# A change to a kernel

A Trainium2 kernel in raw Bass. Each change is traced through the code before it is run; then its result is given, and at the end why.

## The inputs

The reference program's inputs, by name, type and shape:

~~~text
L0_attn_u: float32 [4, 1024, 256]
L0_attn_log_neg_real: float32 [64]
L0_attn_imag: float32 [64]
L0_attn_B_mat: float32 [64, 256]
L0_attn_C_mat: float32 [256, 64]
L0_attn_D: float32 [256]
L0_attn_gamma: float32 [256]
L0_attn_beta: float32 [256]
L0_ffn_gate_w: float32 [64, 256]
L0_ffn_gate_bias: float32 [64]
L0_ffn_eg_w: float32 [64, 128, 256]
L0_ffn_eu_w: float32 [64, 128, 256]
L0_ffn_ed_w: float32 [64, 256, 128]
L0_ffn_sg_w: float32 [256, 256]
L0_ffn_su_w: float32 [256, 256]
L0_ffn_sd_w: float32 [256, 256]
L1_attn_Wq: float32 [256, 1024]
L1_attn_bq: float32 [1024]
L1_attn_Wk: float32 [256, 1024]
L1_attn_bk: float32 [1024]
L1_attn_Wv: float32 [256, 1024]
L1_attn_bv: float32 [1024]
L1_attn_Wo: float32 [1024, 256]
L1_attn_bo: float32 [256]
L1_ffn_w_gate: int32 [768, 256]
L1_ffn_w_up: int32 [768, 256]
L1_ffn_w_down: int32 [256, 768]
~~~

## The kernel

This version passes the check below. Parts that the changes do not touch are left out, as marked.

~~~python
import math
from contextlib import ExitStack
import concourse.bass as bass
from concourse import mybir
ALU = mybir.AluOpType
ACT = mybir.ActivationFunctionType
AX = mybir.AxisListType
F32 = mybir.dt.float32
BF16 = mybir.dt.bfloat16
I32 = mybir.dt.int32
P = 128
BATCH, SEQ, D = 4, 1024, 256
# ... lines 13 to 23 left out
H, C = 16, 64
HC = H * C
# ... lines 26 to 32 left out
def view(ap, dims, offset=0):
    return bass.AP(tensor=ap.tensor, offset=ap.offset + offset, ap=[list(ap.ap[0])] + [list(d) for d in dims])
def wait(eng, sem, value):
    if isinstance(value, int) and value <= 0:
        return
    eng.wait_ge(sem, value)
def settle(eng, sem):
    eng.sem_inc(sem, 1)
class Chain:
    def __init__(self, eng, sem):
        self.eng, self.sem, self.n = eng, sem, 0
    def __call__(self, ins):
        self.mark(ins)
        self.join()
    def mark(self, ins):
        self.n += 1
        ins.then_inc(self.sem, 1)
# ... lines 50 to 54 left out
    def sb(self, name, shape, dt=F32):
        return self.ctx.enter_context(self.nc.sbuf_tensor(f"{self.tag}_{name}", shape, dt))
# ... lines 57 to 62 left out
def make_constants(nc, a, k):
    k.ident = a.sb("ident", [P, P])
# ... lines 65 to 71 left out
    with nc.Block() as block:
        @block.gpsimd
        def _(pool):
            c = Chain(pool, s)
            c.mark(nc.gpsimd.memset(k.ident[:], 0.0))
# ... lines 77 to 82 left out
            c.mark(nc.gpsimd.affine_select(out=k.ident[:], in_=k.ident[:], compare_op=ALU.not_equal, fill=1.0,
# ... lines 84 to 101 left out
def normalise_and_route(nc, k, io, scratch):
    with ExitStack() as ctx:
# ... lines 104 to 124 left out
        turned, evacuated, logit_done, score_done, zeroed = (
            a.sem(s) for s in ("turned", "evac", "logit", "score", "zeroed"))
# ... lines 127 to 130 left out
        with nc.Block() as block:
            @block.sync
            def _(sp):
# ... lines 134 to 140 left out
                sp.wait_ge(zeroed, 1)
                fill = scratch["slot_x"].rearrange("(q p s) d -> q p (s d)", q=FILLS, p=P)
                for q in range(FILLS):
                    sp.dma_start(fill[q].rearrange("p (r n) -> p r n", n=ZERO_ROW),
                                 view(k.zeros[:], [[0, SLOTS * D // (FILLS * P * ZERO_ROW)], [1, ZERO_ROW]])
# ... lines 146 to 153 left out
                for dst, name in ((k.gamma, "gamma"), (k.beta, "beta")):
                    sp.dma_start(dst[:], io[name].partition_broadcast(P)).then_inc(k.ssm_in, 16)
# ... lines 156 to 159 left out
            def _(pool):
                nc.gpsimd.memset(k.zeros[:], 0.0).then_inc(zeroed, 1)
# ... lines 162 to 164 left out
                nc.gpsimd.memset(view(keep[:], [[E, QUARTER]]), 0.0).then_inc(masks, 1)
# ... lines 166 to 188 left out
            def _(pe):
                def score_tile(n):
                    pe.wait_ge(evacuated, n + 1)
                    q, i = divmod(n, QUARTER)
                    for c in range(DC):
                        ins = nc.tensor.matmul(logits[q][:, i, :], k.xnT[:, c, n * P:(n + 1) * P], gate_wT[:, c, :],
                                               start=(c == 0), stop=(c == DC - 1), skip_group_check=True)
                    ins.then_inc(logit_done, 1)
                pe.wait_ge(w_in, 32)
                for n in range(NT + 2):
                    if n < NT:
                        pe.wait_ge(xn_done, n + 1)
                        wait(pe, evacuated, n - 3)
                        for c in range(DC):
                            ins = nc.tensor.transpose(turn[n % 4][:, c, :], k.xn[:, n, c * P:(c + 1) * P], k.ident[:])
                        ins.then_inc(turned, 1)
# ... lines 205 to 214 left out
            def _(dve):
# ... lines 216 to 224 left out
                def normalise(q):
                    dve.wait_ge(pow_done, q + 1)
                    for n in range(q * QUARTER, (q + 1) * QUARTER):
                        v.tensor_scalar(k.xn[:, n, :], k.x[:, n, :], mv[:, n, 0:1], rstd[:, n:n + 1],
                                        ALU.subtract, ALU.mult).then_inc(xn_done, 1)
                def select(q):
                    sc, ms, cb = score[:, tiles(q), :], key[:, tiles(q), :], comb[:, tiles(q), :]
                    dve.wait_ge(score_done, q + 1)
                    c(v.tensor_tensor(sc, sc, view(gate_bias[:], [[0, QUARTER], [1, E]]), ALU.add))
                    c(v.tensor_reduce(gm[:], sc.rearrange("p n (g e) -> p n g e", g=GROUPS), AX.X, ALU.max))
                    other = view(gm[:], [[GROUPS, QUARTER], [0, GROUPS], [1, GROUPS]])
                    own = view(gm[:], [[GROUPS, QUARTER], [1, GROUPS], [0, GROUPS]])
                    a4 = view(cmpa[:], [[E, QUARTER], [GROUPS, GROUPS], [1, GROUPS]])
                    b4 = view(cmpb[:], [[E, QUARTER], [GROUPS, GROUPS], [1, GROUPS]])
                    c.mark(v.tensor_tensor(a4, other, own, ALU.is_gt))
                    c(v.tensor_tensor(b4, other, own, ALU.is_equal))
                    c(v.tensor_tensor(b4, b4, view(k.tri8[:], [[0, QUARTER], [GROUPS, GROUPS], [1, GROUPS]]), ALU.mult))
# ... lines 242 to 244 left out
                    c(v.tensor_tensor(view(ms, [[EG, QUARTER * GROUPS], [1, EG]]),
                                      view(sc, [[EG, QUARTER * GROUPS], [1, EG]]),
                                      view(rank[:], [[1, QUARTER * GROUPS], [0, EG]]), ALU.mult))
# ... lines 248 to 250 left out
                    thr = view(top8[:, tiles(q), :], [[8, QUARTER], [0, E]], TOPK - 1)
                    gt, eq = view(cmpa[:], [[E, QUARTER], [1, E]]), view(cmpb[:], [[E, QUARTER], [1, E]])
# ... lines 253 to 258 left out
                    c(v.tensor_tensor(cb, cb, view(small[:], [[1, QUARTER], [0, E]]), ALU.is_le))
# ... lines 260 to 266 left out
                    c(v.tensor_tensor(cb, cb, view(small[:], [[1, QUARTER], [0, E]]), ALU.mult))
# ... lines 268 to 287 left out
                c(v.tensor_tensor(base[:], ends[:], blocks[:], ALU.subtract))
                c(v.tensor_scalar(base[:], base[:], float(P), 1.0, ALU.mult, ALU.add))
                c(v.tensor_tensor(excl[:], excl[:], tot[:], ALU.subtract))
# ... lines 291 to 294 left out
                c(v.tensor_tensor(key[:], key[:], view(base[:], [[0, NT], [1, E]]), ALU.add))
# ... lines 296 to 305 left out
                for h in range(2):
                    v.tensor_scalar(diag[:, h, :], k.ident[:], bexp[:, h:h + 1], None, ALU.mult).then_inc(diag_done, 1)
# ... lines 308 to 311 left out
                for j in range(TOPK):
                    c(v.tensor_tensor(gt[:], key[:], view(top8[:], [[8, NT], [0, E]], j), ALU.is_equal))
# ... lines 314 to 316 left out
def recurrence_and_shared(nc, k, io, scratch):
    with ExitStack() as ctx:
# ... lines 319 to 342 left out
        with nc.Block() as block:
            W_ALL = 16 * 14
            @block.scalar
            def _(act):
                act.wait_ge(w_in, W_ALL)
                c = Chain(act, act_step)
                c(nc.scalar.activation(sv[:, 0:1], vec[:, 0:1], ACT.Exp))
                nc.scalar.activation(sv[:, 1:2], sv[:, 0:1], ACT.Exp, scale=-1.0).then_inc(e_done, 1)
# ... lines 351 to 373 left out
            def _(dve):
# ... lines 375 to 378 left out
                for h in range(DC):
                    v.tensor_scalar(diag[:, h, :], k.ident[:], skip[:, h:h + 1], None, ALU.mult).then_inc(diag_done, 1)
# ... lines 381 to 384 left out
                c(v.tensor_scalar(kk[:], kk[:], ROUND_MAGIC, None, ALU.subtract))
                for part in (TWO_PI_HI, TWO_PI_MID, TWO_PI_LO):
                    c(v.scalar_tensor_tensor(out=ang[:], in0=kk[:], scalar=-part, in1=ang[:], op0=ALU.mult, op1=ALU.add))
# ... lines 388 to 403 left out
                c(v.scalar_tensor_tensor(out=fr, in0=ni, scalar=w, in1=t0, op0=ALU.mult, op1=ALU.subtract))
# ... lines 405 to 412 left out
                c(v.scalar_tensor_tensor(out=be, in0=fi, scalar=k.top_half[:], in1=t0, op0=ALU.mult,
                                         op1=ALU.subtract))
                c.mark(v.memset(ct[:, 0:1], 1.0))
                c(v.memset(st[:, 0:1], 0.0))
                for m in range(LOG_SEQ):
# ... lines 418 to 420 left out
                    c(v.scalar_tensor_tensor(out=ct[:, hi], in0=ct[:, lo], scalar=cs[:, m:m + 1], in1=tmp[:, lo],
                                             op0=ALU.mult, op1=ALU.subtract))
# ... lines 423 to 465 left out
                for n in range(NT):
                    c.mark(v.tensor_scalar(xs[:, n, :], xs[:, n, :], mv[:, n, 0:1], rstd[:, n:n + 1],
                                           ALU.subtract, ALU.mult))
                c.join()
                c(v.tensor_tensor(xs[:], xs[:], view(gamma[:], [[0, NT], [1, D]]), ALU.mult))
                c(v.tensor_tensor(k.x[:], k.x[:], xs[:], ALU.add))
            @block.tensor
            def _(pe):
                pe.wait_ge(w_in, W_ALL)
                def states_in(b):
                    for h in range(HALF):
                        n = b * HALF + h
                        wait(pe, z_free, n - 1)
                        for c in range(DC):
                            ins = nc.tensor.matmul(z[h][:], bT[:, c, :], k.xnT[:, c, n * 512:(n + 1) * 512],
                                                   start=(c == 0), stop=(c == DC - 1))
                        ins.then_inc(z_done, 1)
                states_in(0)
                for b in range(BATCH):
# ... lines 485 to 488 left out
                    for j in range(8):
# ... lines 490 to 492 left out
                        for h in range(DC):
                            ins = nc.tensor.matmul(y[n % 2][:, h * P:(h + 1) * P], k.xnT[:, h, n * P:(n + 1) * P],
                                                   diag[:, h, :], start=False, stop=(h == DC - 1))
                        ins.then_inc(y_done, 1)
                def up(q):
                    for i in range(NSH):
                        n = q * NSH + i
                        wait(pe, sh_done, n)
                        for dst, w in ((ups, suT), (gps, sgT)):
                            for c in range(DC):
                                ins = nc.tensor.matmul(dst[:], w[:, c, i * P:(i + 1) * P],
                                                       k.xnT[:, c, q * 512:(q + 1) * 512],
                                                       start=(c == 0), stop=(c == DC - 1))
                        ins.then_inc(g_done, 1)
# ... lines 507 to 522 left out
def routed_experts(nc, k, io, scratch):
    RING = 8
    TURNS = SLOT_BLOCKS // RING
    with ExitStack() as ctx:
# ... lines 527 to 547 left out
        with nc.Block() as block:
# ... lines 549 to 556 left out
            def _(pe):
                def turn(j, i):
                    pe.wait_ge(x_in[j], i * 16 + 16)
                    wait(pe, xT_ready, done(i, j) - 2)
                    for c in range(DC):
                        ins = nc.tensor.transpose(tr[j % 2][:, c, :], xr[j][:, c * P:(c + 1) * P], k.ident[:])
                    ins.then_inc(turned, 1)
                def up(j, i):
# ... lines 565 to 567 left out
                    for s in range(2):
                        for c in range(DC):
                            ins = nc.tensor.matmul(gu[j % 2][:, s, :], w[j][:, (2 * s + c) * P:(2 * s + c + 1) * P],
                                                   xT[j][:, c, :], start=(c == 0), stop=(c == DC - 1))
                    ins.then_inc(gu_done, 1)
# ... lines 573 to 636 left out
def combine(nc, k, io, scratch):
    with ExitStack() as ctx:
        a = Alloc(nc, ctx, "cmb")
        RING, GROUP, LATE = 4, 8, 2
# ... lines 641 to 653 left out
        with nc.Block() as block:
# ... lines 655 to 672 left out
            def _(dve):
                v = nc.vector
                c = Chain(dve, dve_step)
                def weights():
# ... lines 677 to 681 left out
                    c.mark(v.memset(k.keep_max[:], 0.0))
                    c.mark(v.memset(k.keep_min[:], 0.0))
                    c.mark(v.memset(k.part_rows[:], 0.0))
                    c(v.tensor_copy(parts, rest[:]))
                    c.mark(v.memset(k.keep_max[:, :, 0], -3.0e38))
                    c.mark(v.memset(k.keep_min[:, :, 0], 3.0e38))
                    for row in (0, 64, 96):
                        c.mark(v.memset(k.part_rows[row:row + 1, :], 1.0))
                    c(v.tensor_tensor(rest[:], rest[:], parts, ALU.subtract))
                    c(v.tensor_copy(parts[64:128, :], rest[64:128, :]))
                    c(v.tensor_tensor(rest[64:128, :], rest[64:128, :], parts[64:128, :], ALU.subtract))
                    c(v.tensor_copy(parts[96:128, :], rest[96:128, :]))
                def normalise(g):
                    dve.wait_ge(pow_done, g + 1)
                    for n in range(g * GROUP, (g + 1) * GROUP):
                        v.tensor_scalar(k.xn[:, n, :], k.x[:, n, :], mv[:, n, 0:1], rstd[:, n:n + 1],
                                        ALU.subtract, ALU.mult).then_inc(xn_done, 1)
                    dve.wait_ge(xn_done, (g + 1) * GROUP)
                    dve.wait_ge(bo_in, 16)
                    v.tensor_tensor(k.x[:, members(g), :], k.x[:, members(g), :],
                                    view(bo[:], [[0, GROUP], [1, D]]), ALU.add).then_inc(x2_done, 1)
                for n in range(NT):
                    dve.wait_ge(y_in[n % RING], 16 * TOPK * (n // RING + 1))
                    for j in range(TOPK):
                        ins = v.scalar_tensor_tensor(out=k.x[:, n, :], in0=y[n % RING][:, j, :],
                                                     scalar=k.choice_w[:, j, n:n + 1], in1=k.x[:, n, :],
                                                     op0=ALU.mult, op1=ALU.add)
                        if j < TOPK - 1:
                            c(ins)
                    ins.then_inc(summed, 1)
                    dve.wait_ge(summed, n + 1)
                    c.mark(v.bn_stats(stats[:, n, :], k.x[:, n, :]))
                    if n % GROUP == GROUP - 1:
                        c.join()
                        for i in range(n + 1 - GROUP, n + 1):
                            v.bn_aggr(mv[:, i, :], stats[:, i, :]).then_inc(moments, 1)
                    if n >= GROUP + LATE and (n - LATE) % GROUP == 0:
                        normalise((n - LATE) // GROUP - 1)
                    if n == NT // 2 - 1:
                        weights()
                normalise(NT // GROUP - 1)
                dve.wait_ge(dequant, 3)
            @block.tensor
            def _(pe):
                for n in range(NT):
                    pe.wait_ge(xn_done, n + 1)
                    wait(pe, evacuated, n - 1)
                    for c in range(DC):
                        ins = nc.tensor.transpose(tr[n % 2][:, c, :], k.xn[:, n, c * P:(c + 1) * P], k.ident[:])
                    ins.then_inc(turned, 1)
            @block.scalar
            def _(act):
                for n in range(NT):
                    act.wait_ge(turned, n + 1)
                    wait(act, xT_out[n % RING], 16 * (n // RING))
                    nc.scalar.copy(xT[:, n % RING], tr[n % 2][:]).then_inc(evacuated, 1)
            @block.sync
            def _(sp):
                sp.dma_start(bo[:], io["bo"].partition_broadcast(P)).then_inc(bo_in, 16)
                for i, name in enumerate(("WqT", "WkT", "WvT")):
                    sp.dma_start(k.wqkv[i][:], io[name].rearrange("(c p) n -> p c n", p=P)).then_inc(w_in, 16)
                for i, name in enumerate(("bq", "bk", "bv")):
                    sp.dma_start(rest[:, i * HC:(i + 1) * HC], io[name].partition_broadcast(P)).then_inc(w_in, 16)
                sp.dma_start(k.wo[:], io["Wo"].rearrange("(c p) n -> p c n", p=P)).then_inc(w_in, 16)
                for i, (name, c) in enumerate((("wgT", DC), ("wuT", DC), ("wdT", HT))):
                    sp.dma_start(stage[i][:].rearrange("p (c n) -> p c n", c=c),
                                 io[name].rearrange("(c p) n -> p c n", p=P)).then_inc(w_in, 16)
                for n in range(NT):
                    sp.wait_ge(evacuated, n + 1)
                    sp.dma_start(scratch["xT"][n], xT[:, n % RING].rearrange("p c t -> p (c t)")
                                 ).then_inc(xT_out[n % RING], 16)
                    if n % GROUP == GROUP - 1:
                        sp.wait_ge(x2_done, n // GROUP + 1)
                        sp.dma_start(tokens(scratch["x2"])[:, members(n // GROUP), :],
                                     k.x[:, members(n // GROUP), :]).then_inc(x2_out, 16)
                sp.dma_start(scratch["xT"][NT], xT[:, RING - 1].rearrange("p c t -> p (c t)")
                             ).then_inc(xT_out[RING - 1], 16)
                sp.wait_ge(x2_out, 16 * NT // GROUP)
                for j in range(RING):
                    sp.wait_ge(xT_out[j], 16 * (NT // RING + (j == RING - 1)))
# ... lines 762 to 768 stand in the diff
    out = []
    for a, rows, low, high in ((0, 4, 0, BLK), (1, 4, 0, BLK), (3, 4, 0, BLK // 2), (2, 4, 0, BLK), (3, 4, BLK // 2, BLK)):
        for r in range(low, high, rows):
            out.append((a, r, rows, C - a * BLK - r))
    return out
CHUNKS = plan_chunks()
NCH = len(CHUNKS)
def held_by(c):
# ... lines 777 to 795 stand in the diff
        xT = [a.sb(f"xT{i}", [P, DC, P]) for i in range(2)]
        x2 = a.sb("x2", [P, D])
        log_den, inv, inv2 = (a.sb(s, [P, NB * P]) for s in ("log_den", "inv", "inv2"))
        attnT = a.sb("attnT", [P, HC // P, P])
        gu_sb = a.sb("gu_sb", [P, NUP, 2, 2, P])
        hid = a.sb("hid", [P, NUP, 2, P])
        out_sb = a.sb("out_sb", [P, D])
        num, den = [a.ps(f"num{i}") for i in range(2)], [a.ps(f"den{i}") for i in range(2)]
        kp, vp = a.ps("kp"), a.ps("vp")
        work, misc = a.ps("work"), a.ps("misc")
        x2_in, y_out, padded = (a.sem(s) for s in ("x2_in", "y_out", "padded"))
        xT_in = [a.sem(f"xT_in{u}") for u in range(2)]
        work_done, k_out, q_out, v_out, up_out, scanned, max_step = (
            a.sem(s) for s in ("work_done", "k_out", "q_out", "v_out", "up_out", "scanned", "max_step"))
        kp_ready, vp_ready, mult_done, sub_done, exp_done, pv_done = (
            a.sem(s) for s in ("kp", "vp", "mult", "sub", "exp", "pv"))
        num_done, den_done, log_done, inv_ready, newton = (
            a.sem(s) for s in ("num_done", "den_done", "log_done", "inv_ready", "newton"))
        silu_done, hid_done, acc_done, y_ready, settled, zeroed = (
            a.sem(s) for s in ("silu", "hid", "acc", "y_ready", "settled", "zeroed"))
        def unit_loop(eng, unit):
            for t in range(2):
                for h in range(2):
                    unit(t, t, h)
            with eng.Fori(1, NT // 2) as i:
                for u in range(2):
                    for h in range(2):
                        unit(i * 2 + u, u, h)
        def first(t):
            return isinstance(t, int) and t == 0
        def count(n, c):
            return n * NCH + (c + 1)
# ... lines 828 to 838 stand in the diff
        def by_key(x, c):
            a, r, rows, n = CHUNKS[c]
            return view(x, [[0, rows], [1, n * HU]])
        with nc.Block() as block:
            @block.gpsimd
# ... lines 844 to 857 stand in the diff
            def _(sp):
                def load(t, u):
                    if not isinstance(t, int) or t >= 2:
                        sp.wait_ge(work_done, work_use(t - 2, "U2"))
                        settle(sp, settled)
                    sp.dma_start(xT[u][:].rearrange("p c t -> p (c t)"),
                                 scratch["xT"][bass.ds(t, 1)].rearrange("o p n -> (o p) n")).then_inc(xT_in[u], 16)
                def finish(t):
                    wait(sp, y_ready, t)
                    settle(sp, settled)
                    sp.dma_start(x2[:], tokens(scratch["x2"])[:, bass.ds(t, 1), :].rearrange("p o d -> p (o d)")
                                 ).then_inc(x2_in, 16)
                    sp.wait_ge(y_ready, t + 1)
                    settle(sp, settled)
                    sp.dma_start(tokens(io["out"])[:, bass.ds(t, 1), :].rearrange("p o d -> p (o d)"), out_sb[:]
                                 ).then_inc(y_out, 16)
                def unit(t, u, h):
                    if h == 0:
                        load(t + 1, 1 - u)
                        if not first(t):
                            finish(t - 1)
                load(0, 0)
                unit_loop(sp, unit)
                finish(NT - 1)
                sp.wait_ge(y_out, 16 * NT)
            @block.gpsimd
            def _(pool):
                def maxima(n, h, step):
                    turned = [[1, C], [C, HU]]
                    rows = lambda x: view(x[:], [[HU, C], [1, HU]])
                    if step == 0:
                        pool.wait_ge(scanned, n * 2 + 2)
                        pool.wait_ge(q_out, n + 1)
                        nc.gpsimd.tensor_tensor(rows(m[h]), view(k_top[:], turned), rows(m[h]), ALU.mult
                                                ).then_inc(max_step, 1)
                    elif step == 1:
                        nc.gpsimd.tensor_tensor(rows(fall), view(k_low[:], turned), rows(fall), ALU.mult
                                                ).then_inc(max_step, 1)
                    else:
                        pool.wait_ge(max_step, n * 3 + 2)
                        nc.gpsimd.tensor_tensor(m[h][:, 0:HALF], m[h][:, 0:HALF], fall[:], ALU.subtract
                                                ).then_inc(max_step, 1)
                def gated(t):
                    pool.wait_ge(silu_done, t + 1)
                    nc.gpsimd.tensor_tensor(hid[:], hid[:], gu_sb[:, :, 1], ALU.mult).then_inc(hid_done, 1)
                MAXIMA = ({11: 0, 13: 1, 14: 2}, {7: 0, 10: 1, 14: 2})
                GATED = (1, 15)
                def unit(t, u, h):
                    n = t * 2 + h
                    for c in range(NCH):
# ... lines 908 to 914 stand in the diff
                        if (h, c) == GATED:
                            gated(t)
                for step in range(3):
                    maxima(0, 0, step)
                unit_loop(pool, unit)
            @block.scalar
            def _(act):
                def keep_k(n, use):
                    act.wait_ge(work_done, use)
                    wait(act, kp_ready, n)
                    nc.scalar.copy(view(kk[:], [[HU, C], [1, HU]]), view(work[:], [[1, C], [C, HU]])).then_inc(k_out, 1)
                def keep_q(n, h, use):
                    act.wait_ge(work_done, use)
                    wait(act, mult_done, (n - 1) * NCH)
                    nc.scalar.copy(q[h][:, 0:HALF], work[:])
                    wait(act, sub_done, (n - 1) * NCH)
                    nc.scalar.activation(m[h][:, 0:HALF], work[:], ACT.Relu)
                    wait(act, max_step, n * 3)
                    nc.scalar.activation(fall[:], work[:], ACT.Relu, scale=-1.0).then_inc(q_out, 1)
                def keep_v(n, use):
                    act.wait_ge(work_done, use)
                    wait(act, vp_ready, n)
                    nc.scalar.copy(vv[:], work[:]).then_inc(v_out, 1)
                def keep_up(t, r, use):
                    act.wait_ge(work_done, use)
                    wait(act, hid_done, t)
                    nc.scalar.copy(gu_sb[:, r].rearrange("p s h t -> p (s h t)"), work[:]).then_inc(up_out, 1)
                def show_k(n):
                    act.wait_ge(k_out, n + 1)
                    wait(act, mult_done, n * NCH)
                    nc.scalar.copy(kp[:], kk[:]).then_inc(kp_ready, 1)
                def show_v(n):
                    act.wait_ge(v_out, n + 1)
                    wait(act, pv_done, n * NCH)
                    nc.scalar.copy(vp[:], vv[:]).then_inc(vp_ready, 1)
                def reciprocal(n, h):
                    act.wait_ge(den_done, count(n, NCH - 1))
                    wait(act, newton, n * 3)
                    nc.scalar.activation(log_den[:], den[h][:], ACT.Ln).then_inc(log_done, 1)
                    act.wait_ge(log_done, n + 1)
                    nc.scalar.activation(inv[:], log_den[:], ACT.Exp, scale=-1.0).then_inc(inv_ready, 1)
                def silu(t):
                    act.wait_ge(up_out, t * NUP + NUP)
                    wait(act, acc_done, t)
                    nc.scalar.activation(hid[:], gu_sb[:, :, 0], ACT.Silu).then_inc(silu_done, 1)
                KEEP_K, KEEP_Q, KEEP_V = (1, 1), (6, 6), (10, 10)
                KEEP_UP = {(1, 0): 0, (1, 11): 1, (1, 13): 2}
                SHOW_V, SHOW_K, SUMS, SILU = (0, 0), (13, 13), (2, 3), (1, 14)
                def unit(t, u, h):
                    n = t * 2 + h
# ... lines 965 to 971 stand in the diff
                        if c == SUMS[h] and not (first(t) and h == 0):
                            reciprocal(n - 1, 1 - h)
                        if c == KEEP_K[h]:
                            keep_k(n + 1, work_use(t, "K" + tag))
                        if c == KEEP_Q[h]:
                            keep_q(n + 1, 1 - h, work_use(t, "Q" + tag))
                        if c == KEEP_V[h]:
                            keep_v(n + 1, work_use(t, "V" + tag))
                        if (h, c) in KEEP_UP:
                            r = KEEP_UP[h, c]
                            keep_up(t, r, work_use(t, f"U{r}"))
                        if (h, c) == SILU:
                            silu(t)
                        if c == SHOW_K[h]:
                            show_k(n + 1)
                keep_k(0, 1)
                keep_q(0, 0, 2)
                keep_v(0, 3)
                show_k(0)
                unit_loop(act, unit)
                reciprocal(2 * NT - 1, 1)
            @block.vector
            def _(dve):
                v = nc.vector
# ... lines 996 to 1011 stand in the diff
                        dve.wait_ge(k_out, n + 1)
                        wait(dve, max_step, n * 3)
                        v.tensor_tensor_scan(k_top[:], flat(keep_max), work[:], 0.0, ALU.add, ALU.max
                                             ).then_inc(scanned, 1)
                    else:
                        v.tensor_tensor_scan(k_low[:], flat(keep_min), work[:], 0.0, ALU.add, ALU.min
                                             ).then_inc(scanned, 1)
                def divide(n, h, t, step):
                    if step == 0:
                        dve.wait_ge(inv_ready, n + 1)
                        v.tensor_tensor(den[h][:], den[h][:], inv[:], ALU.mult).then_inc(newton, 1)
                    elif step == 1:
                        dve.wait_ge(newton, n * 3 + 1)
                        v.scalar_tensor_tensor(out=inv2[:], in0=den[h][:], scalar=2.0, in1=inv[:],
                                               op0=ALU.subtract, op1=ALU.mult).then_inc(newton, 1)
                    else:
                        dve.wait_ge(newton, n * 3 + 2)
                        dve.wait_ge(num_done, count(n, NCH - 1))
                        wait(dve, acc_done, t)
                        v.scalar_tensor_tensor(out=attnT[:, NB * h:NB * h + NB, :].rearrange("p c t -> p (c t)"),
                                               in0=num[h][:], scalar=-1.0, in1=inv2[:], op0=ALU.mult, op1=ALU.mult
                                               ).then_inc(newton, 1)
                def output(t):
                    dve.wait_ge(acc_done, t + 1)
                    dve.wait_ge(x2_in, 16 * (t + 1))
                    wait(dve, y_out, 16 * t)
                    v.tensor_tensor(out_sb[:], misc[:, 0:D], x2[:], ALU.add).then_inc(y_ready, 1)
                SCAN = ({4: 0, 5: 1}, {4: 0, 5: 1})
                DIVIDE = ({10: 0, 12: 1, 13: 2}, {7: 0, 10: 1, 13: 2})
                OUTPUT = (1, 6)
                def unit(t, u, h):
                    n = t * 2 + h
                    before = t if h else t - 1
                    started = not (first(t) and h == 0)
                    for c in range(NCH):
                        products(n, h, c)
                        if c >= LAG:
                            times_v(n, c - LAG)
                        elif started:
                            times_v(n - 1, NCH + c - LAG)
                        if c in SCAN[h]:
                            scan(n + 1, SCAN[h][c])
                        if c in DIVIDE[h] and started:
                            divide(n - 1, 1 - h, before, DIVIDE[h][c])
                        if (h, c) == OUTPUT and not first(t):
                            output(t - 1)
                for step in range(2):
                    scan(0, step)
                unit_loop(dve, unit)
                for c in range(NCH - LAG, NCH):
                    times_v(2 * NT - 1, c)
                for step in range(3):
                    divide(2 * NT - 1, 1, NT - 1, step)
                output(NT - 1)
            @block.tensor
            def _(pe):
                def project_low(t, u, which, half):
                    pe.wait_ge(xT_in[u], 8 * (t - u) + 16)
                    nc.tensor.matmul(work[:], xT[u][:, 0, :], wqkv[which][:, 0, half * 512:half * 512 + 512],
                                     start=True, stop=False)
                def project_high(u, which, half):
                    nc.tensor.matmul(work[:], xT[u][:, 1, :], wqkv[which][:, 1, half * 512:half * 512 + 512],
                                     start=False, stop=False)
                    nc.tensor.matmul(work[:], part_rows[:], bias[:, which, half * 512:half * 512 + 512],
                                     start=False, stop=True).then_inc(work_done, 1)
                def up(u, r, s):
                    w = (wgT, wuT)[s]
                    for h in range(2):
                        tile = 2 * r + h
                        for c in range(DC):
                            ins = nc.tensor.matmul(work[:, (2 * s + h) * P:(2 * s + h + 1) * P],
                                                   w[:, c, tile * P:(tile + 1) * P], xT[u][:, c, :],
# ... lines 1084 to 1095 stand in the diff
                def sum_den(n, h, c):
# ... lines 1097 to 1108 stand in the diff
                        wait(pe, y_ready, t)
                    if step < 3:
                        for i in (2 * step, 2 * step + 1):
                            nc.tensor.matmul(misc[:, 0:D], hid[:, i // 2, i % 2, :], wdT[:, i, :], start=(i == 0),
                                             stop=False)
                        return
                    if step == 3:
                        pe.wait_ge(newton, t * 6 + 6)
                    for i in (2 * step - 6, 2 * step - 5):
                        ins = nc.tensor.matmul(misc[:, 0:D], attnT[:, i, :], wo[:, i, :], start=False,
                                               stop=(i == HC // P - 1))
                    if step == 6:
                        ins.then_inc(acc_done, 1)
                K_LOW, K_HIGH, Q_LOW, Q_HIGH, V_LOW, V_HIGH = (0, 0), (0, 0), (2, 3), (3, 4), (5, 5), (6, 6)
                UP = {(0, 11): ((0, 0),), (0, 13): ((0, 1),), (1, 7): ((1, 0), (1, 1)), (1, 8): ((2, 0), (2, 1))}
                DOWN = {(0, 0): (0, 1), (0, 8): (2, 3), (0, 15): (4,), (1, 0): (5,), (1, 2): (6,)}
                def up_free(t, r):
                    if r == 2:
                        pe.wait_ge(up_out, t * NUP + 2)
                    else:
                        pe.wait_ge(v_out, t * 2 + (2 + r))
                def unit(t, u, h):
                    n = t * 2 + h
                    half, tx, ux = (1, t, u) if h == 0 else (0, t + 1, 1 - u)
                    for c in range(NCH):
                        sum_den(n, h, c)
                        if c == K_LOW[h]:
                            if h == 0:
                                wait(pe, up_out, t * NUP)
                                if first(t):
                                    pe.wait_ge(v_out, 1)
                            else:
                                pe.wait_ge(up_out, t * NUP + 1)
                            project_low(tx, ux, 1, half)
                        if c == K_HIGH[h]:
                            project_high(ux, 1, half)
                        if c == Q_LOW[h]:
                            pe.wait_ge(scanned, n * 2 + 4)
                            project_low(tx, ux, 0, half)
                        if c == Q_HIGH[h]:
                            project_high(ux, 0, half)
                        if c == V_LOW[h]:
                            pe.wait_ge(q_out, n + 2)
                            project_low(tx, ux, 2, half)
                        if c == V_HIGH[h]:
                            project_high(ux, 2, half)
                        for r, s in UP.get((h, c), ()):
                            if s == 0:
                                up_free(t, r)
                            up(u, r, s)
                        if c:
                            sum_num(n, h, c - 1)
                        elif not (first(t) and h == 0):
                            sum_num(n - 1, 1 - h, NCH - 1)
                        if not first(t):
                            for step in DOWN.get((h, c), ()):
                                down(t - 1, step)
                project_low(0, 0, 1, 0)
                project_high(0, 1, 0)
                pe.wait_ge(scanned, 2)
                project_low(0, 0, 0, 0)
                project_high(0, 0, 0)
                pe.wait_ge(q_out, 1)
                project_low(0, 0, 2, 0)
                project_high(0, 2, 0)
                unit_loop(pe, unit)
                sum_num(2 * NT - 1, 1, NCH - 1)
                for step in range(7):
                    down(NT - 1, step)
class Shared:
    pass
def lay_out_shared(k, a):
    first = {"xnT": (DC, T), "bT": (DC, P), "cT": (D,), "sgT": (DC, NSH * P), "suT": (DC, NSH * P), "sdT": (NSH, D),
             "gamma": (D,), "beta": (D,), "zeros": (ZERO_ROW,), "bu": (2, SEQ)}
    last = {"wq": (DC, HC), "wk": (DC, HC), "wv": (DC, HC), "wo": (HC // P, D), "wgT": (DC, HID), "wuT": (DC, HID),
            "wdT": (HT, D), "keep_max": (HU, C), "keep_min": (HU, C)}
    sizes = lambda table: sum(math.prod(shape) for shape in table.values())
    region = a.sb("region", [P, max(sizes(first), sizes(last))])
    def carve(table):
        parts, at = [], 0
        for shape in table.values():
            part = region[:, at:at + math.prod(shape)]
            at += math.prod(shape)
            parts.append(part.rearrange("p (a b) -> p a b", a=shape[0]) if len(shape) == 2 else part)
        return parts
    k.xnT, k.bT, k.cT, k.sgT, k.suT, k.sdT, k.gamma, k.beta, k.zeros, k.bu = carve(first)
    wq, wk, wv, k.wo, k.wgT, k.wuT, k.wdT, k.keep_max, k.keep_min = carve(last)
    k.wqkv = [wq, wk, wv]
    k.bias, k.part_rows = a.sb("bias", [P, 3, HC], BF16), a.sb("part_rows", [P, P], BF16)
def build(nc, io, scratch):
    k = Shared()
    with ExitStack() as outer:
        a = Alloc(nc, outer, "k")
        make_constants(nc, a, k)
        lay_out_shared(k, a)
        with ExitStack() as early:
            b = Alloc(nc, early, "e")
            k.x, k.xn = b.sb("x", [P, NT, D]), b.sb("xn", [P, NT, D])
            k.slot = b.sb("slot", [P, NT, 8], I32)
# ... lines 1208 to 1216 left out
def kernel(**inputs):
# ... lines 1218 to 1224 left out
    def by_channel(w):
        return w.reshape(-1, 2, H // 2, C).transpose(0, 1, 3, 2).reshape(w.shape)
# ... lines 1227 to 1252 left out
~~~

## The check

Each version is built for the chip and then run in the instruction-level simulator with its race detector on. The run must end, and the outputs must be finite and agree with the reference within bounds. A version can fail by a data race, a semaphore race, a deadlock, NaN or inf, wrong values, a read of memory that it has not written, or a refusal by the build. The simulator fills memory that was never written with NaN and refuses most reads of bytes that still belong to an earlier tile. The race detector takes semaphore waits and drains, with what follows from them, as order. Queue order serves between TensorE's matmuls and transposes, except in the row-tile case below; on another engine it does not order a compute instruction's write after an earlier compute instruction's read, whatever the distance. It also counts as data races, when nothing orders them, two engines on one PSUM bank and 32-partition quadrant, reads included; two matmuls from different row tiles of one tiling mode into one bank and quadrant; and two Pool instructions in which different Q7 cores both read or both write the same 16 partitions, the cores being counted from each operand's start partition. A wait on an engine's compute instruction covers its earlier compute instructions. Most reads of SBUF or PSUM bytes last written under another tensor's name are refused, padding included.

## Change 1, to the kernel above

~~~diff
--- before.py
+++ after.py
@@ -762,7 +762,9 @@
 HU = H // 2
 BLK = 16
 NB = C // BLK
-FRAME, FRAME_W = (C + 3) * HU, (BLK + 4) * HU
+FRAMES = [(C + 3) * HU, (C - BLK + 3) * HU, (C + 3) * HU, (BLK + 4) * HU]
+STARTS = [0, BLK * FRAMES[0], 0, BLK * (FRAMES[0] + FRAMES[1])]
+ALL_ROWS = BLK * (FRAMES[0] + FRAMES[1] + FRAMES[3])
 QL = (C + 4) * HU
 HALF = C * HU
 def plan_chunks():
@@ -777,19 +779,19 @@
     a, r, rows, n = CHUNKS[c]
     for back in range(1, NCH + 1):
         b, low, held, m = CHUNKS[(c - back) % NCH]
-        if (a == 3) == (b == 3) and low < r + rows and r < low + held:
+        if STARTS[a] == STARTS[b] and low < r + rows and r < low + held:
             return c - back
 HELD_BY = [held_by(c) for c in range(NCH)]
 NUP = HT // 2
 USES = {"K1": 1, "Q1": 2, "V1": 3, "U0": 4, "K0": 5, "Q0": 6, "V0": 7, "U1": 8, "U2": 9}
 NWORK = len(USES)
-LAG = 3
+LAG = 4
 def attention_and_ffn(nc, k, io, scratch):
     with ExitStack() as ctx:
         a = Alloc(nc, ctx, "at")
         wqkv, bias, part_rows, wo, wgT, wuT, wdT = k.wqkv, k.bias, k.part_rows, k.wo, k.wgT, k.wuT, k.wdT
         keep_max, keep_min = k.keep_max, k.keep_min
-        s_all, pv_all = (a.sb(s, [P, BLK * FRAME + BLK * FRAME_W]) for s in ("s", "pv"))
+        s_all = a.sb("s", [P, ALL_ROWS])
         q = [a.sb(f"q{i}", [P, QL]) for i in range(2)]
         m = [a.sb(f"m{i}", [P, QL]) for i in range(2)]
         kk, vv, k_low, k_top, fall = (a.sb(s, [P, HALF]) for s in ("k", "v", "k_low", "k_top", "fall"))
@@ -828,11 +830,10 @@
         def work_use(t, name):
             return t * NWORK + (3 + USES[name])
         def s_row(x):
-            return (x % BLK) * FRAME if x < 3 * BLK else BLK * FRAME + (x % BLK) * FRAME_W
-        def part(buf, c):
+            return STARTS[x // BLK] + (x % BLK) * FRAMES[x // BLK]
+        def part(c):
             a, r, rows, n = CHUNKS[c]
-            width = FRAME if a < 3 else FRAME_W
-            return view(buf[:], [[width + HU, rows], [1, n * HU]], s_row(a * BLK + r) + r * HU)
+            return view(s_all[:], [[FRAMES[a] + HU, rows], [1, n * HU]], s_row(a * BLK + r) + r * HU)
         def by_query(x, c):
             a, r, rows, n = CHUNKS[c]
             return view(x, [[HU, rows], [1, n * HU]], (a * BLK + r) * HU)
@@ -844,14 +845,13 @@
             def _(pool):
                 for t in (q[0], q[1], m[0], m[1]):
                     nc.gpsimd.memset(t[:, HALF:QL], 0.0).then_inc(padded, 1)
-                nc.gpsimd.memset(view(pv_all[:], [[FRAME, BLK], [1, BLK * HU]]), 0.0).then_inc(padded, 1)
-                nc.gpsimd.memset(view(pv_all[:], [[FRAME_W, BLK], [1, BLK * HU]], BLK * FRAME), 0.0).then_inc(padded, 1)
-                pool.wait_ge(padded, 6)
+                nc.gpsimd.memset(view(s_all[:], [[FRAMES[1], BLK], [1, BLK * HU]], STARTS[1]), 0.0).then_inc(padded, 1)
+                pool.wait_ge(padded, 5)
             @block.vector
             def _(dve):
                 v = nc.vector
-                v.memset(view(s_all[:], [[FRAME, BLK], [1, BLK * HU]]), 0.0).then_inc(zeroed, 1)
-                v.memset(view(s_all[:], [[FRAME_W, BLK], [1, BLK * HU]], BLK * FRAME), 0.0).then_inc(zeroed, 1)
+                v.memset(view(s_all[:], [[FRAMES[0], BLK], [1, BLK * HU]]), 0.0).then_inc(zeroed, 1)
+                v.memset(view(s_all[:], [[FRAMES[3], BLK], [1, BLK * HU]], STARTS[3]), 0.0).then_inc(zeroed, 1)
                 dve.wait_ge(zeroed, 2)
         with nc.Block() as block:
             @block.sync
@@ -908,7 +908,7 @@
                         if c == 0:
                             pool.wait_ge(max_step, n * 3 + 3)
                         pool.wait_ge(mult_done, count(n, c))
-                        nc.gpsimd.tensor_tensor(part(s_all, c), part(s_all, c), by_query(m[h][:], c), ALU.subtract
+                        nc.gpsimd.tensor_tensor(part(c), part(c), by_query(m[h][:], c), ALU.subtract
                                                 ).then_inc(sub_done, 1)
                         if c in MAXIMA[h]:
                             maxima(n + 1, 1 - h, MAXIMA[h][c])
@@ -965,7 +965,7 @@
                     tag = str(1 - h)
                     for c in range(NCH):
                         act.wait_ge(sub_done, count(n, c))
-                        nc.scalar.activation(part(s_all, c), part(s_all, c), ACT.Exp, scale=C ** -0.5
+                        nc.scalar.activation(part(c), part(c), ACT.Exp, scale=C ** -0.5
                                              ).then_inc(exp_done, 1)
                         if c == SHOW_V[h]:
                             show_v(n)
@@ -996,16 +996,14 @@
                 def products(n, h, c):
                     if c == 0:
                         dve.wait_ge(kp_ready, n + 1)
-                    wait(dve, den_done, count(n, HELD_BY[c]))
-                    wait(dve, pv_done, count(n, HELD_BY[c]))
-                    v.tensor_tensor(part(s_all, c), by_query(q[h][:], c), by_key(kp[:], c), ALU.mult
+                    wait(dve, num_done, count(n, HELD_BY[c]))
+                    v.tensor_tensor(part(c), by_query(q[h][:], c), by_key(kp[:], c), ALU.mult
                                     ).then_inc(mult_done, 1)
                 def times_v(n, c):
-                    dve.wait_ge(exp_done, count(n, c))
+                    dve.wait_ge(den_done, count(n, c))
                     if c == 0:
                         dve.wait_ge(vp_ready, n + 1)
-                    wait(dve, num_done, count(n, HELD_BY[c]))
-                    v.tensor_tensor(part(pv_all, c), part(s_all, c), by_key(vp[:], c), ALU.mult).then_inc(pv_done, 1)
+                    v.tensor_tensor(part(c), part(c), by_key(vp[:], c), ALU.mult).then_inc(pv_done, 1)
                 def scan(n, step):
                     flat = lambda x: x[:].rearrange("p h c -> p (h c)")
                     if step == 0:
@@ -1084,12 +1082,12 @@
                                                    start=(c == 0), stop=(c == DC - 1))
                     if s == 1:
                         ins.then_inc(work_done, 1)
-                def sum_rows(dst, buf, c):
+                def sum_rows(dst, c):
                     a, r0, rows, width = CHUNKS[c]
                     for x in range(a * BLK + r0, a * BLK + r0 + rows):
                         for b in range(a, NB):
                             at = s_row(x) + (b - a) * P
-                            ins = nc.tensor.matmul(dst[:, b * P:(b + 1) * P], buf[:, at:at + P], k.ident[:],
+                            ins = nc.tensor.matmul(dst[:, b * P:(b + 1) * P], s_all[:, at:at + P], k.ident[:],
                                                    start=(x == 0 and b == 0), stop=False, is_transpose=True,
                                                    skip_group_check=True)
                     return ins
@@ -1097,12 +1095,12 @@
                     if c == 0:
                         wait(pe, newton, n * 3 - 4)
                     pe.wait_ge(exp_done, count(n, c))
-                    sum_rows(den[h], s_all, c).then_inc(den_done, 1)
+                    sum_rows(den[h], c).then_inc(den_done, 1)
                 def sum_num(n, h, c):
                     if c == 0:
                         wait(pe, newton, n * 3 - 3)
                     pe.wait_ge(pv_done, count(n, c))
-                    sum_rows(num[h], pv_all, c).then_inc(num_done, 1)
+                    sum_rows(num[h], c).then_inc(num_done, 1)
                 def down(t, step):
                     if step == 0:
                         pe.wait_ge(hid_done, t + 1)
~~~

### Trace

1. The diff, hunk by hunk.
 - Constants: `FRAME, FRAME_W` become `FRAMES`, `STARTS`, `ALL_ROWS`.
 - `held_by` compares `STARTS`. `LAG` goes from 3 to 4. `pv_all` goes away and `s_all` is resized.
 - `s_row` and `part` use the new tables, on `s_all` only.
 - Setup memsets: Pool zeroes the second region of `s_all`, DVE the first and third. The `padded` target goes from 6 to 5.
 - Pool subtract and ACT exp: `part(c)`, in place as before.
 - `products`: waits on `den_done` and `pv_done` are replaced by `num_done`.
 - `times_v`: waits `den_done` where it waited `exp_done`, loses its `num_done` wait, and writes in place.
 - `sum_rows`, `sum_den`, `sum_num` read `s_all`.

2. Layout. HU = 8, BLK = 16, C = 64. `FRAMES` = 536, 408, 536, 160; `STARTS` = 0, 8576, 0, 15104; `ALL_ROWS` = 17664 floats. The old pair took 2 x 11136 = 22272 floats, so space shrinks. Row r of block a starts at r*8 in its frame, and the last row of a 4-row chunk ends at (64 - 16a + 3)*8: 536, 408, 280, 152. Each fits its frame. The transposes read (64 - 16a)*8 = 512, 384, 256, 128 elements from the frame start, below those ends or inside them. No row spills into the next.

3. Does every byte that a transpose reads have a writer? The head of row r, elements 0 to 8r, is never written by `part`, so it needs the zeros. The memsets cover the first 128 elements of 16 rows at 0, 8576 and 15104. Blocks 0 and 2 share frames with the same row starts, so the heads survive. Pool makes four `padded` increments plus one, matching `pool.wait_ge(padded, 5)`; DVE makes two and waits for 2. The regions are disjoint, so the two engines do not overlap in this setup block.

4. Reuse order. The chunks are 0-3 for a=0, 4-7 for a=1, 8-9 for a=3, 10-13 for a=2, 14-15 for a=3. `HELD_BY` becomes -6..-3 for 0-3, -12..-9 for 4-7, -8 and -7 for 8-9, 0..3 for 10-13, -2 and -1 for 14-15. `products` waits `num_done`, which PE posts after `pv_done`, which DVE posts after `den_done`, which follows `exp_done`, `sub_done` and `mult_done`. One wait therefore covers all earlier users of the bytes. At n = 0 the non-positive targets are skipped by `wait`, and those chunks have only the zero fill before them.

5. The in-place multiply. `v.tensor_tensor(part(c), part(c), by_key(vp[:], c), ALU.mult)` overwrites what `sum_den` reads. `dve.wait_ge(den_done, count(n, c))` orders that. Only `vp` is in PSUM, which respects the one-PSUM-input limit that the Trainium skill's PSUM page gives for VectorE. Output and input have the same pattern, so no shifted overlap arises. No race appears here.

6. The price of the new wait is that DVE at step c now needs PE to have reached `sum_den(n, c - 4)`. Formerly `times_v` needed only ACT's exp, plus an older `num_done` and, for chunk 0, `vp_ready` as now. Can PE be blocked on DVE at that point? Three PE waits reach forward to DVE.

7. First, `pv_done` in `sum_num(n, c - 1)` at PE step c. Take c = 5: chunk 4 is multiplied at DVE step 8, which needs `den_done` for chunk 4, given at PE step 4. Products 5 to 8 wait on the unit before. This closes. Wraparound: `products(n, 2)` needs `num_done` for (n-1, 12); `times_v(n - 1, 12)` runs at DVE step 0 of unit n, earlier, and PE sums it at its step 13 of unit n-1. This closes too.

8. Second, `pe.wait_ge(scanned, n * 2 + 4)` at PE step 2 (h = 0) or 3 (h = 1). The second scan is at DVE step 5, behind `times_v(n, 1)`, which needs `den_done` for chunk 1. PE posted that at step 1, before its wait, so this one closes.

9. Third, `newton` in `down`. `DOWN` has `(0, 8): (2, 3)`, called as `down(t - 1, step)`. At step 3 PE executes `pe.wait_ge(newton, t * 6 + 6)` with that argument t-1, so the target is 6t. For t = 1 it is 6.

10. Who brings `newton` to 6? Each `divide` posts three increments. `divide(n - 1, ...)` for unit n = 2 is the divide of unit 1: its three steps move the count from 3 to 6. With h = 0, `DIVIDE` is `{10: 0, 12: 1, 13: 2}`, so the sixth increment is issued at DVE step 13 of unit 2. Thus PE at its step 8 is waiting for DVE's step 13.

11. What precedes that divide on DVE? In `unit`, each c runs `products`, then `times_v(n, c - LAG)`, then scans, then `divide`. At c = 13 `times_v(2, 9)` comes first. It waits `den_done` >= count(2, 9) = 2*16 + 10 = 42.

12. How far has PE come? `sum_den(n, h, c)` opens each PE step, and `down` closes it. Before blocking at step 8 of unit 2, PE has issued 32 `den_done` increments for units 0 and 1, and nine for chunks 0 to 8: total 41. The 42nd belongs to `sum_den(2, 0, 9)`, at PE step 9, behind the blocked wait.

13. Could another path release either side? `newton` is incremented only in `divide`, on DVE; `den_done` only in `sum_den`, on PE. PE's wait precedes its later instructions on its stream, and DVE's likewise. At DVE step 12, `times_v(2, 8)` needs 41 and passes, so DVE does reach step 13; `products(2, 13)` needs `num_done` for chunk 3, posted at PE step 4, so it is issued. The next instruction stops for ever. At t = 0 the call is guarded by `if not first(t)`, so the first meeting is t = 1, in the unrolled head of `unit_loop`.

14. Cross-check against the old text: at step 13 with LAG 3, `times_v(2, 10)` waited `exp_done` for chunk 10 and `num_done` for chunk 4, which PE posts at step 5. Neither depended on PE step 9, so the old cycle did not exist. Raising `LAG` to 4 shifts the need to chunk 9, still one past chunk 8.

15. Weighing: layout, zero fill and reuse orders hold on the printed lines. The cycle of steps 9 to 13 has fixed counts (newton 5 against 6, den_done 41 against 42) and is met on every schedule. The forecast is a deadlock between PE and DVE in unit 2.

Verdict before the run: it deadlocks (chance of passing: 3 in 100).

### Result

The version deadlocked.

~~~text
DeadlockException: Deadlock detected!
simulate(): machine quiescent with 48 timeline(s) still parked — deadlock:
  core 0 I-5728: parked on SemWait { wait: SyncWait { sync_type: semaphore, id: 224, ant_name: Some("at_y_ready"), wait_mode: sem_ge_imm, wait_value: Some(1), wait_reg: None }, receive_overhead_ns: 0 }
  core 0 I-5916: parked on SemWait { wait: SyncWait { sync_type: semaphore, id: 212, ant_name: Some("at_mult"), wait_mode: sem_ge_imm, wait_value: Some(47), wait_reg: None }, receive_overhead_ns: 35 }
  core 0 I-6505: parked on SemWait { wait: SyncWait { sync_type: semaphore, id: 212, ant_name: Some("at_mult"), wait_mode: sem_ge_imm, wait_value: Some(48), wait_reg: None }, receive_overhead_ns: 8 }
  core 0 I-7271: parked on SemWait { wait: SyncWait { sync_type: semaphore, id: 217, ant_name: Some("at_den_done"), wait_mode: sem_ge_imm, wait_value: Some(42), wait_reg: None }, receive_overhead_ns: 7 }
[cut]
~~~

## Trying a fix

Steps 9 to 13 found this fault. The line with `at_den_done` and 42 is the wait of `times_v(2, 9)` on DVE. `down(0, 3)` must follow `sum_den(2, 0, 9)`, so it moves one PE step later; `LAG` and the in-place product stay.

~~~diff
--- before.py
+++ after.py
@@ -1120,5 +1120,5 @@
                 K_LOW, K_HIGH, Q_LOW, Q_HIGH, V_LOW, V_HIGH = (0, 0), (0, 0), (2, 3), (3, 4), (5, 5), (6, 6)
                 UP = {(0, 11): ((0, 0),), (0, 13): ((0, 1),), (1, 7): ((1, 0), (1, 1)), (1, 8): ((2, 0), (2, 1))}
-                DOWN = {(0, 0): (0, 1), (0, 8): (2, 3), (0, 15): (4,), (1, 0): (5,), (1, 2): (6,)}
+                DOWN = {(0, 0): (0, 1), (0, 8): (2,), (0, 9): (3,), (0, 15): (4,), (1, 0): (5,), (1, 2): (6,)}
                 def up_free(t, r):
                     if r == 2:
~~~

At PE step 9 `sum_den` posts 42 before `down` waits for `newton` 6. DVE then passes `times_v(2, 9)` and issues the last divide; `products(2, 13)` needs only chunk 3 summed. The order of the sums in `misc` is unchanged. The other waits were followed with the longer lag: `show_v` now needs DVE step 3, which needs no later PE step than 15 of the old unit. A race hidden by the deadlock remains possible. Chance of passing: 88 in 100.

The patched version passed the check.

The run confirms that the deadlock is gone; the patched version was not run on a chip. The patch cures the fault by moving one `newton` wait, with its two matmuls, one PE step later; the in-place product and `LAG` stay. "Must follow" holds only with `DIVIDE` kept: were its last two steps moved to DVE steps 11 and 12, the last would come after `times_v(2, 8)`, which passes, so that might serve too; that was not run.

## Why change 1 failed

The deciding rule is from the code: each engine's stream meets its waits in order, so a wait that cannot be met also holds back the increments behind it. Before the change the same `DOWN` line was safe, since DVE's waits up to the last divide needed no PE work behind that wait. A chip would hang too; the Trainium skill's page on debugging hangs names unsatisfiable semaphore waits as a cause. Not run there.

The trace in hindsight. The forecast was right, and steps 9 to 13 decided it. The count of three in step 6 takes in only waits on DVE's own semaphores. With h = 1 the wait on `v_out` at PE step 7 also reaches forward, through `keep_v` on ACT and the subtract on Pool, to the product of DVE step 10; it closes, since DVE needs `den_done` only up to chunk 5 before that product. The message confirms the count of step 11, and its `at_mult` waits agree with step 13, where `products(2, 13)` is issued as the 46th product. The part shown does not print the PE wait on `newton`; the patched version, which differs only in the PE step at which that wait and its matmuls stand, bears that half out. It also keeps the layout and reuse order of steps 2 to 5, and passes with them.

To carry over. When a wait is added, or moved from one engine's semaphore to another's (here `exp_done` to `den_done`), list the waits on that second engine's stream that stand before the increment now needed, and check whether any of them needs, directly or through other engines, work which the waiting engine (here DVE) issues after the new wait.
